# A change to a kernel

A Trainium2 kernel in raw Bass. Each change is traced through the code before it is run; then its result is given, and at the end why.

## The inputs

From the reference program:

~~~python
kernel_name = 'mk_lm_tower_d1_tok_ids768_r4_ff0b1b'
~~~

The reference program's inputs, by name, type and shape:

~~~text
x: int32 [8, 256]
L0_tok_emb: float32 [8000, 192]
L0_tok_Wq: float32 [192, 768]
L0_tok_bq: float32 [768]
L0_tok_Wk: float32 [192, 768]
L0_tok_bk: float32 [768]
L0_tok_Wv: float32 [192, 768]
L0_tok_bv: float32 [768]
L0_tok_Wo: float32 [768, 192]
L0_tok_bo: float32 [192]
L0_tok_W1: float32 [192, 768]
L0_tok_b1: float32 [768]
L0_tok_W2: float32 [768, 192]
L0_tok_b2: float32 [192]
L0_tok_ln1_w: float32 [256, 192]
L0_tok_ln1_b: float32 [256, 192]
L0_tok_ln2_w: float32 [256, 192]
L0_tok_ln2_b: float32 [256, 192]
L0_attn_qkv_w: float32 [576, 192]
L0_attn_qkv_b: float32 [576]
L0_attn_proj_w: float32 [192, 192]
L0_attn_proj_b: float32 [192]
L0_attn_q_norm_w: float32 [16]
L0_attn_k_norm_w: float32 [16]
L0_ffn_gamma_in: float32 [192]
L0_ffn_slots1: float32 [8, 16, 192]
L0_ffn_gamma2: float32 [8, 192]
L0_ffn_w_slot2: float32 [8, 192, 768]
L0_ffn_w1: float32 [8, 4, 192, 1024]
L0_ffn_b1: float32 [8, 4, 1024]
L0_ffn_w2: float32 [8, 4, 512, 192]
L0_ffn_b2: float32 [8, 4, 192]
~~~

## The kernel

This version passes the check below. Parts that the changes do not touch are left out, as marked.

~~~python
from contextlib import ExitStack
import numpy as np
import concourse.bass as bass
from concourse import mybir
ALU = mybir.AluOpType
ACT = mybir.ActivationFunctionType
AX = mybir.AxisListType
F32 = mybir.dt.float32
BF16 = mybir.dt.bfloat16
U32 = mybir.dt.uint32
P = 128
BATCH, SEQ, DIM = 8, 256, 192
# ... lines 13 to 17 left out
HC = TOK_HID // P
HEADS, HDIM = 12, 16
QUADS, QH = 3, 4
SUM = HDIM
GROUP = 64
GPS = SEQ // GROUP
# ... lines 24 to 26 left out
HID = 512
REST = DIM - P
BUFS = 8
# ... lines 30 to 32 left out
ROWS = 4
# ... lines 34 to 50 left out
class Shared:
    def __init__(self):
        self.t = {}
        self.own, self.before = [], []
# ... lines 55 to 57 left out
        self.before, self.before_scope = self.own, self.own_scope
        self.own, self.own_scope = [], ExitStack()
    def stage_semaphore(self, semaphore):
# ... lines 61 to 66 left out
def fold_weights(nc, g):
    g.next_stage()
    with ExitStack() as ctx:
        sb = lambda name, shape, dt=F32: ctx.enter_context(nc.sbuf_tensor(name, shape, dt))
        sem = lambda name: g.stage_semaphore(nc.semaphore(name))
# ... lines 72 to 76 left out
        w2 = sb("w2", [P, HC, DIM])
# ... lines 78 to 85 left out
        loaded_qk = sem("loaded_qk")
        loaded_v = sem("loaded_v")
        loaded_1 = sem("loaded_1")
        loaded_bias = sem("loaded_bias")
        loaded_slots = sem("loaded_slots")
        zeroed = sem("zeroed")
        row_set = sem("row_set")
        folded = sem("folded")
        slots_squared = sem("slots_squared")
        slots_logged = sem("slots_logged")
        slots_rooted = sem("slots_rooted")
        slots_normed = sem("slots_normed")
        slots_turned = sem("slots_turned")
        ident_zeroed = sem("ident_zeroed")
        masks_zeroed = sem("masks_zeroed")
# ... lines 101 to 144 left out
        def _(act):
            act.dma_start(wk_t[:, :, :], g.d["wk_t"]).then_inc(loaded_qk, 16)
            act.dma_start(wo[:, :, :], g.d["wo"]).then_inc(loaded_v, 16)
            act.dma_start(w2[:, :, :], g.d["w2"]).then_inc(loaded_1, 16)
# ... lines 149 to 160 left out
        def _(pe):
# ... lines 162 to 170 left out
            for n, (lhs, rhs, loaded) in enumerate(((wv_t, wo, loaded_v), (w1_t, w2, loaded_1))):
# ... lines 172 to 179 left out
                for c in range(2):
                    bank = g.ps[2 + 2 * n + c]
                    for j in range(HC):
                        last = nc.tensor.matmul(bank[0:AUG, 0:DIM], lhs[:, j, c * HALF:c * HALF + AUG],
                                                rhs[:, j, :], start=(j == 0), stop=(c == 0 and j == HC - 1))
                    if c == 1:
                        last = nc.tensor.matmul(bank[0:AUG, 0:DIM], last_row[:, :], tail_bias[:, n, :],
# ... lines 187 to 214 left out
def keep_busy(nc, g, bank, count):
    for _ in range(count):
        nc.tensor.matmul(g.ps[bank][:, 0:P], g.ident[:, :], g.ident[:, :], start=True, stop=True)
def token_mixer(nc, g):
    g.next_stage()
    with ExitStack() as ctx:
        def sb(name, shape, dt=F32):
            return [ctx.enter_context(nc.sbuf_tensor(f"{name}{s}", shape, dt)) for s in range(WIDE)]
        sem = lambda name: g.stage_semaphore(nc.semaphore(name))
# ... lines 224 to 226 left out
        value = sb("value", [P, TPS, DIM])
# ... lines 228 to 234 left out
        one = lambda name, shape: ctx.enter_context(nc.sbuf_tensor(name, shape, F32))
# ... lines 236 to 240 left out
        tok = {n: sem("tok_" + n) for n in (
            "placed", "turned", "turned_kept", "keys", "keys_kept", "values", "values_kept", "scores",
            "maxed", "exped", "inverted", "probs_turned", "probs_kept", "mixed", "added", "stats1",
            "stats2", "squared", "stats3", "stats_summed", "stats_kept", "var_ready", "logged", "rooted",
            "weighted", "normed", "fed", "gelued", "weight_made", "preset",
            "qk_preset", "zero_summed")}
        def at(i, s, per=1, n=1):
# ... lines 248 to 263 left out
        def _(pool):
# ... lines 265 to 289 left out
            def place(i):
                for s in range(WIDE):
                    pool.wait_ge(tok["added"], 3 * WIDE * (i - 1) + 2 * (s + 1))
                    nc.gpsimd.nop(nofuse=True)
                    nc.gpsimd.tensor_tensor(placed[s][:, :, :], g.h[:, ds(TPS * (WIDE * i + s), TPS), :],
                                            g.t["pos"], ALU.add).then_inc(tok["placed"], 1)
# ... lines 296 to 299 left out
        def _(pe):
            pe.wait_ge(g.consts_set, 2)
            def turn(i, ahead):
                for s in range(WIDE):
                    pe.wait_ge(tok["placed"], at(i, s))
                    if ahead:
                        pe.wait_ge(tok["gelued"], WIDE * (i - 1) + s + 1)
# ... lines 307 to 312 left out
            def body(i, more):
# ... lines 314 to 350 left out
                for s in range(WIDE):
                    pe.wait_ge(tok["probs_kept"], at(i, s))
                    for t in range(TPS):
                        for m in range(TPS):
                            last = nc.tensor.matmul(
                                g.ps[2 * s + 1][:, t * DIM:(t + 1) * DIM], prob_t[s][:, m, t * P:(t + 1) * P],
                                value[s][:, m, :], start=(m == 0), stop=(m == TPS - 1))
                    last.then_inc(tok["mixed"], 1)
# ... lines 359 to 388 left out
        def _(act):
            act.wait_ge(g.consts_set, 2)
            def turned_copy(i, s, which, bank):
                act.wait_ge(tok["turned"], nth(i, s, which))
                nc.scalar.copy(g.xt[s][0:HALF, :, :], g.ps[bank][0:HALF, :].rearrange("p (c n) -> p c n", c=2)
# ... lines 394 to 402 left out
            def body(i, more):
                for s in range(WIDE):
                    act.wait_ge(tok["values"], at(i, s))
                    nc.scalar.copy(value[s][:, :, :],
# ... lines 407 to 418 left out
                for s in range(WIDE):
                    act.wait_ge(tok["fed"], at(i, s))
                    nc.scalar.activation(f_out[s][:, :, :],
                                         g.ps[2 * s][:, 0:TPS * DIM].rearrange("p (t n) -> p t n", t=TPS),
                                         ACT.Gelu).then_inc(tok["gelued"], 1)
# ... lines 424 to 434 left out
        def _(dve):
            dve.wait_ge(g.gathered, 16 * TILES)
            dve.wait_ge(g.mixer_operands_loaded, 16 * len(MIXER_OPERANDS))
            def added(i, which, s):
                return 3 * WIDE * i + (2 * WIDE + s + 1 if which else 2 * (s + 1))
            def sums(s, added):
                dve.wait_ge(tok["added"], added)
                for t in range(TPS):
                    nc.vector.bn_stats(bn[s][:, t, :], y[s][:, t, :]).then_inc(tok["stats1"], 1)
            def stats(i, which):
# ... lines 445 to 452 left out
                nc.vector.tensor_tensor(stat[:, :, 1], stat[:, :, 1], mean_sq[:, :], ALU.add
                                        ).then_inc(tok["stats3"], 1)
            def norm(i, which, weight, bias, out):
# ... lines 456 to 465 left out
                for s in range(WIDE + 1):
# ... lines 467 to 472 left out
                    if s:
                        dve.wait_ge(tok["weighted"], nth(i, s - 1, which))
                        nc.vector.scalar_tensor_tensor(out=out(s - 1), in0=y[s - 1][:, :, :],
                                                       scalar=rstd[:, s - 1:s], in1=bias, op0=ALU.mult, op1=ALU.add
                                                       ).then_inc(tok["normed"], 1)
            for s in range(WIDE):
                nc.vector.tensor_tensor(placed[s][:, :, :], g.h[:, s * TPS:(s + 1) * TPS, :], g.t["pos"], ALU.add
                                        ).then_inc(tok["placed"], 1)
            with dve.Fori(0, BATCH // WIDE) as i:
# ... lines 482 to 486 left out
                for s in range(WIDE):
                    dve.wait_ge(tok["scores"], at(i, s))
                    nc.vector.tensor_reduce(neg_max[s][:, :],
                                            g.ps[2 * s + 1][:, :].rearrange("p (t n) -> p t n", t=TPS),
                                            AX.X, ALU.max, negate=True).then_inc(tok["maxed"], 1)
# ... lines 492 to 498 left out
                for s in range(WIDE):
                    if s:
                        sums(s - 1, added(i, 0, s - 1))
                    dve.wait_ge(tok["mixed"], at(i, s))
                    dve.wait_ge(tok["inverted"], at(i, s))
                    for t in range(TPS):
                        nc.vector.scalar_tensor_tensor(
                            out=y[s][:, t, :], in0=g.ps[2 * s + 1][:, t * DIM:(t + 1) * DIM],
                            scalar=inv_sum[s][:, t:t + 1], in1=placed[s][:, t, :], op0=ALU.mult, op1=ALU.add
                            ).then_inc(tok["added"], 1)
                sums(WIDE - 1, added(i, 0, WIDE - 1))
                stats(i, 0)
                norm(i, 0, g.t["ln_w1"], g.t["ln_b1"], lambda s: y[s][:, :, :])
                for s in range(WIDE):
                    dve.wait_ge(tok["gelued"], at(i, s))
                    nc.vector.tensor_tensor(y[s][:, :, :], y[s][:, :, :], f_out[s][:, :, :], ALU.add
                                            ).then_inc(tok["added"], 1)
                    if s:
                        sums(s - 1, added(i, 1, s - 1))
                sums(WIDE - 1, added(i, 1, WIDE - 1))
# ... lines 519 to 521 left out
def attention(nc, g):
    g.next_stage()
    QK = 2 * TPS * HEADS
    with ExitStack() as ctx:
        sb = lambda name, shape, dt=F32: ctx.enter_context(nc.sbuf_tensor(name, shape, dt))
        sem = lambda name: g.stage_semaphore(nc.semaphore("att_" + name))
# ... lines 528 to 543 left out
        mixed = sb("att_mixed", [P, TPS, HEADS, HDIM])
        mixed_t = g.xt[2]
        S = {n: sem(n) for n in (
# ... lines 547 to 549 left out
            "max_scored", "maxed", "max_turned", "max_kept", "scored", "half_exped", "exped", "mixed", "out_kept",
            "out_turned", "inverted", "divided", "mixed_turned", "mixed_kept", "projected", "added",
            "out_stats", "out_mean_var", "out_logged", "out_rooted", "out_centred", "tokens_made")}
        block = ctx.enter_context(nc.Block())
        MAXES, SCORES, OUT, FRONT = (0, 1), (2, 3), (4, 5), (6, 7)
        flat = lambda a, b: g.psum[:, a:b, :].rearrange("p b n -> p (b n)")
# ... lines 556 to 560 left out
        def quad_cols(n, t, w, quad):
            first = (2 * t + w) * HEADS + quad * QH
            return g.qk[n % 2][:, first:first + QH, :].rearrange("p h d -> p (h d)")
# ... lines 564 to 567 left out
        def _(pe):
# ... lines 569 to 580 left out
            def features(cols, half):
                for t in range(TPS):
                    if half:
                        rows = slice(t * GROUP, (t + 1) * GROUP)
                        last = nc.tensor.matmul(g.ps[FRONT[t]][:, 0:cols.stop - cols.start], x_t[rows, 1, :],
                                                g.t["qkv_w"][rows, 1, cols], start=False, stop=True)
# ... lines 587 to 590 left out
            def make_qk(n):
# ... lines 592 to 594 left out
                features(slice(0, 2 * DIM), half=False)
            def make_qk_rest(n):
                features(slice(0, 2 * DIM), half=True).then_inc(S["qk_made"], 1)
            def make_v(n):
                pe.wait_ge(S["qk_kept"], 2 * n + 2)
                features(slice(2 * DIM, 3 * DIM), half=False)
            def make_v_rest(n):
                features(slice(2 * DIM, 3 * DIM), half=True).then_inc(S["v_made"], 1)
# ... lines 603 to 619 left out
            def scores_and_maxima(score, best):
# ... lines 621 to 637 left out
                for half in range(TPS):
                    if best:
                        for hh in range(2):
                            row = 32 * (2 * bu + hh)
                            last_best = nc.tensor.matmul(
                                g.ps[MAXES[hh]][:, half * SEQ:(half + 1) * SEQ],
                                g.qk_t[bn_ % 2][row:row + HDIM, bq, 0, half * P:(half + 1) * P],
                                g.qk_t[bn_ % 2][row:row + HDIM, bq, 1, :], start=True, stop=True)
                    if score:
                        for hh in range(2):
                            row = 32 * (2 * u + hh)
                            last_score = nc.tensor.matmul(
                                g.ps[SCORES[hh]][:, half * SEQ:(half + 1) * SEQ],
                                g.qk_t[n % 2][row:row + HDIM + 1, q, 1, half * P:(half + 1) * P],
# ... lines 652 to 665 left out
            def mix(n, q):
# ... lines 667 to 671 left out
                if q == 2 and n:
                    pe.wait_ge(S["added"], n)
                bank = g.ps[OUT[q // 2]]
                for m in range(TPS):
                    for j in range(QH):
                        last = nc.tensor.matmul(
                            bank[32 * j:32 * j + 32, (q % 2) * SEQ:(q % 2 + 1) * SEQ],
                            val[n % 2][:, m, QH * q + j, :], prob[j // 2][:, j % 2, m, :],
                            start=(m == 0), stop=(m == TPS - 1))
                last.then_inc(S["mixed"], 1)
# ... lines 682 to 688 left out
            def turn_mixed(n):
                pe.wait_ge(S["divided"], n + 1)
                flat_mixed = mixed[:, :, :, :].rearrange("p t h d -> p t (h d)")
# ... lines 692 to 706 left out
            def warm(n, first, last):
                if n == 0 and first:
                    keep_busy(nc, g, OUT[1], first)
# ... lines 710 to 787 left out
        def _(act):
# ... lines 789 to 816 left out
            def keep_v(n):
                act.wait_ge(S["v_made"], n + 1)
                nc.scalar.copy(val[n % 2][:, :, :, 0:HDIM],
                               g.psum[:, FRONT[0]:FRONT[1] + 1, 0:DIM].rearrange("p t (h d) -> p t h d", d=HDIM)
# ... lines 821 to 825 left out
            def expo(n, q, u):
                act.wait_ge(S["scored"], 2 * (QUADS * n + q) + u + 1)
                if n or q:
                    act.wait_ge(S["mixed"], QUADS * n + q)
# ... lines 830 to 836 left out
            def keep_out(n):
                act.wait_ge(S["mixed"], QUADS * n + QUADS)
# ... lines 839 to 844 left out
            def root_out(n):
                cols = slice(n * TPS, (n + 1) * TPS)
# ... lines 847 to 899 left out
        def _(dve):
# ... lines 901 to 916 left out
            def sum_squares(n):
# ... lines 918 to 920 left out
                nc.vector.tensor_reduce(ss[:, :], sq[:, :, :].rearrange("p t (g d) -> p (t g) d", d=HDIM),
                                        AX.X, ALU.add).then_inc(S["summed"], 1)
# ... lines 923 to 939 left out
            def row_max(n, q, u):
                dve.wait_ge(S["max_scored"], 2 * (QUADS * n + q) + u + 1)
                first = QH * q + 2 * u
                to = g.qk[n % 2][:, :, HDIM].rearrange("p (t w h) -> p w h t", t=TPS, w=2)[:, 0, first:first + 2, :]
                nc.vector.tensor_reduce(to, flat(MAXES[0], MAXES[1] + 1).rearrange("p (h t n) -> p h t n", h=2, n=SEQ),
                                        AX.X, ALU.max, negate=True).then_inc(S["maxed"], 1)
# ... lines 946 to 948 left out
            def divide(n):
                by_head = g.psum[:, OUT[0]:OUT[1] + 1, 0:QUADS * P].rearrange("p t (h c) -> p t h c", c=32)
# ... lines 951 to 957 left out
                nc.vector.tensor_tensor(mixed[:, :, :, :], by_head[:, :, :, 0:HDIM],
                                        inv[:, :, :].unsqueeze(3).broadcast_to((P, TPS, HEADS, HDIM)), ALU.mult
                                        ).then_inc(S["divided"], 1)
            def add(n):
                dve.wait_ge(S["projected"], n + 1)
                state = g.h[:, TPS * n:TPS * (n + 1), :]
                nc.vector.tensor_tensor(state, state,
                                        g.ps[OUT[1]][:, 0:TPS * DIM].rearrange("p (t d) -> p t d", t=TPS), ALU.add
                                        ).then_inc(S["added"], 1)
            def out_stats(n):
                dve.wait_ge(S["added"], n + 1)
# ... lines 969 to 974 left out
            def body(n):
# ... lines 976 to 996 left out
                if prev:
                    add(n - 1)
# ... lines 999 to 1010 left out
            add(BATCH - 1)
# ... lines 1012 to 1048 left out
def first_slots(nc, g):
    g.next_stage()
    with ExitStack() as ctx:
        def sb(name, shape, count):
            return [ctx.enter_context(nc.sbuf_tensor(f"fs_{name}{s}", shape, F32)) for s in range(count)]
        sem = lambda name: g.stage_semaphore(nc.semaphore("fs_" + name))
        one = lambda name, shape: ctx.enter_context(nc.sbuf_tensor("fs_" + name, shape, F32))
# ... lines 1056 to 1071 left out
        S = {n: sem(n) for n in (
            "centred", "weighted", "turned", "kept", "logits",
# ... lines 1074 to 1079 left out
        FEATS = lambda t: slice(1 + t * DIM, 1 + (t + 1) * DIM)
        AND_ONE = lambda t: slice(t * (DIM + 1), (t + 1) * (DIM + 1))
        def slots_of(gr):
            t = gr // 2
            first = t * (DIM + 1) + 1 - t
            return g.ps[SLOTS[gr % 2]][:, first:first + DIM]
        def chunks(t):
            return ((slice(0, P), 2 * t), (slice(0, REST) if t == 0 else slice(REST, P), 1))
        block = ctx.enter_context(nc.Block())
        @block.tensor
        def _(pe):
            def turn(n):
                if n >= NX:
                    pe.wait_ge(S["weighted"], n - NX + 1)
                if n in (1, 2):
                    pe.wait_ge(S["kept"], n)
# ... lines 1096 to 1101 left out
            def logits(n):
                pe.wait_ge(S["kept"], n + 1)
                if n >= 2:
                    pe.wait_ge(S["comb_exped"], TPS * (n - 1))
                for part in range(2):
                    for to_slots in (True, False):
                        for t in range(TPS):
                            rows, c = chunks(t)[part]
                            of_x, of_phi = x_t[n % 2][rows, c, :], g.phi_t[rows, c, :]
                            lhs, rhs = (of_phi, of_x) if to_slots else (of_x, of_phi)
                            first = 0 if to_slots else P
                            last = nc.tensor.matmul(g.ps[LOGITS(n)[t]][:, first:first + P], lhs, rhs,
                                                    start=(part == 0 and to_slots), stop=(part == 1),
                                                    skip_group_check=True)
                last.then_inc(S["logits"], 1)
            def turn_comb(n):
                pe.wait_ge(S["combined"], n + 1)
                pe.wait_ge(S["kept"], min(n + 4, BATCH))
# ... lines 1120 to 1123 left out
            def turn_disp(n):
                pe.wait_ge(S["disp_exped"], GPS * (n + 1))
                pe.wait_ge(S["kept"], min(n + 3, BATCH))
# ... lines 1127 to 1132 left out
            def make_slots(n):
# ... lines 1134 to 1136 left out
                for t in range(TPS):
                    for half in range(2):
                        rows = slice(GROUP * half, GROUP * (half + 1))
                        last = nc.tensor.matmul(g.ps[SLOTS[half]][:, AND_ONE(t)], disp[n % 2][rows, t, :],
                                                x[n % NX][rows, AND_ONE(t)], start=True, stop=True)
# ... lines 1142 to 1151 left out
            def turn_means(n):
                pe.wait_ge(S["mean_rows_kept"], n + 1)
                for c in range(2):
                    last = nc.tensor.transpose(g.ps[MEANS][:, 2 * P + c * P:2 * P + (c + 1) * P],
                                               mean_rows[n % 2][:, c * REST:c * REST + P], g.ident[:, :])
# ... lines 1157 to 1183 left out
        def _(act):
            act.wait_ge(g.consts_set, 2)
            def keep(n):
                act.wait_ge(S["turned"], n + 1)
                if n >= 2:
                    act.wait_ge(S["logits"], n - 1)
                nc.scalar.copy(x_t[n % 2][:, :, :], g.ps[TURN][:, 0:3 * P].rearrange("p (c n) -> p c n", c=3)
                               ).then_inc(S["kept"], 1)
            def disp_exp(n):
# ... lines 1193 to 1195 left out
                for gr in range(GPS):
                    t, half = gr // 2, gr % 2
                    nc.scalar.activation(disp_t[n % 2][:, gr * GROUP:(gr + 1) * GROUP],
                                         g.ps[LOGITS(n)[t]][:, half * GROUP:(half + 1) * GROUP], ACT.Exp,
                                         bias=neg_slot[:, n, t, half:half + 1]).then_inc(S["disp_exped"], 1)
# ... lines 1201 to 1227 left out
            keep(0)
            keep(1)
            for n in range(BATCH + 2):
                if n < BATCH:
                    disp_exp(n)
                if n + 2 < BATCH:
                    keep(n + 2)
# ... lines 1235 to 1242 left out
        def _(dve):
            def maxima(n):
                dve.wait_ge(S["logits"], n + 1)
                both = g.psum[:, LOGITS(n)[0]:LOGITS(n)[1] + 1, :]
                nc.vector.tensor_reduce(neg_slot[:, n, :, :], both[:, :, 0:P].rearrange("p t (h n) -> p t h n", h=2),
                                        AX.X, ALU.max, negate=True).then_inc(S["maxed"], 1)
                nc.vector.tensor_reduce(neg_tok[:, n, :], both[:, :, P:2 * P],
                                        AX.X, ALU.max, negate=True).then_inc(S["maxed"], 1)
# ... lines 1251 to 1269 left out
            def keep_means(n):
                dve.wait_ge(S["means_turned"], n + 1)
                for c, to, of in ((0, slice(0, P), slice(0, P)), (1, slice(REST, P), slice(REST, P)),
                                  (1, slice(0, REST), slice(REST, P))):
# ... lines 1274 to 1325 left out
def load_expert(sp, g, n):
    b = n % BUFS
    sp.dma_start(g.w1[b][:, :], g.d["w1"][n // E2, n % E2]).then_inc(g.w1_loaded[b], 16)
    sp.dma_start(g.w2[b][:, :, :], g.d["w2e"][n // E2, n % E2]).then_inc(g.w2_loaded[b], 16)
def second_slots(nc, g):
    g.next_stage()
    with ExitStack() as ctx:
        def sb(name, shape, count):
            return [ctx.enter_context(nc.sbuf_tensor(f"ss_{name}{s}", shape, F32)) for s in range(count)]
        sem = lambda name: g.stage_semaphore(nc.semaphore("ss_" + name))
        one = lambda name: ctx.enter_context(nc.sbuf_tensor("ss_" + name, [P, E1, E2], F32))
# ... lines 1337 to 1339 left out
        S = {n: sem(n) for n in ("made", "squared", "logged", "rooted", "normed", "turned", "kept_v", "kept_s")}
# ... lines 1341 to 1343 left out
        def parts(k, c):
            cols = slice(k * E2 * MEAN, (k + 1) * E2 * MEAN)
            for part, to, of, odd in ((0, slice(0, P), slice(0, P), 0),
                                      (1, slice(REST, P), slice(0, REST), 1)) if c == 0 else (
                                     (2, slice(0, P), slice(0, P), 1), (1, slice(0, REST), slice(REST, P), 0)):
                yield (g.se2_t[to, part, :, cols].rearrange("p q (e m) -> p e q m", e=E2),
# ... lines 1350 to 1352 left out
        def _(sp):
            for k in range(SLOT_BUFS, E1):
                sp.wait_ge(S["made"], k - SLOT_BUFS + 1)
# ... lines 1356 to 1358 left out
        def _(pe):
            def make(k):
# ... lines 1361 to 1368 left out
                for b, part in ((0, slice(0, REST)), (1, slice(REST, P))):
                    last = nc.tensor.matmul(g.ps[MADE(k) + b][:, 0:COLS], means[part, 1, :],
                                            weight[part, 2 * COLS:3 * COLS], start=False, stop=True)
                last.then_inc(S["made"], 1)
            def turn(k):
# ... lines 1374 to 1376 left out
                for c in range(2):
                    for e in range(E2):
                        last = nc.tensor.transpose(g.ps[TURN[c]][:, e * P:(e + 1) * P],
                                                   se[k % 2][:, e, c * REST:c * REST + P], g.ident[:, :])
# ... lines 1381 to 1390 left out
        def _(act):
            def root(k):
                act.wait_ge(S["made"], k + 1)
# ... lines 1394 to 1402 left out
            def keep(k):
                act.wait_ge(S["turned"], k + 1)
                for out, of in parts(k, 1):
                    nc.scalar.copy(out, of).then_inc(S["kept_s"], 1)
            for k in range(E1 + 2):
                if k < E1:
                    root(k)
                if k >= 2:
                    keep(k - 2)
        @block.vector
        def _(dve):
            def norm(k):
# ... lines 1415 to 1417 left out
                nc.vector.tensor_tensor(
                    se[k % 2][:, :, :].rearrange("p (b e) d -> p b e d", b=2),
                    g.psum[:, MADE(k):MADE(k) + 2, 0:COLS].rearrange("p b (e d) -> p b e d", e=2),
                    factor[:, k, :].rearrange("p (b e) -> p b e", b=2).unsqueeze(3).broadcast_to((P, 2, 2, DIM)),
                    ALU.mult).then_inc(S["normed"], 1)
            def keep(k):
                dve.wait_ge(S["turned"], k + 1)
                for out, of in parts(k, 0):
                    nc.vector.tensor_copy(out, of).then_inc(S["kept_v"], 1)
            for k in range(E1 + 1):
                if k < E1:
                    norm(k)
                if k >= 1:
                    keep(k - 1)
def second_dispatch(nc, g):
    g.next_stage()
    with ExitStack() as ctx:
        def sb(name, shape, dt=F32):
            return [ctx.enter_context(nc.sbuf_tensor(f"sd_{name}{s}", shape, dt)) for s in range(W)]
        sem = lambda name: g.stage_semaphore(nc.semaphore("sd_" + name))
        one = lambda name: ctx.enter_context(nc.sbuf_tensor("sd_" + name, [P, BATCH, GPS], F32))
# ... lines 1439 to 1446 left out
        S = {n: sem(n) for n in (
# ... lines 1448 to 1452 left out
        cols4 = lambda bank: bank.rearrange("p (g n) -> p g n", g=GPS)
# ... lines 1454 to 1458 left out
        def _(pe):
            def turn_yn(n):
# ... lines 1461 to 1463 left out
                for q in range(PAIRS):
                    for c in range(3):
                        first = (3 * q + c) * P
                        last = nc.tensor.transpose(g.ps[TURN[q]][:, c * P:(c + 1) * P], flat[:, first:first + P],
                                                   g.ident[:, :])
                last.then_inc(S["yn_turned"], 1)
            def make_logits(n):
# ... lines 1471 to 1473 left out
                for q in range(PAIRS):
                    for odd in range(2):
                        nc.tensor.matmul(g.ps[LOGITS[odd]][:, q * P:(q + 1) * P], yn_t[n % W][:, q, 2 * odd, :],
                                         g.se2_t[:, 2 * odd, n * PAIRS + q, :], start=(q == 0), stop=False,
                                         skip_group_check=True)
                for q in range(PAIRS):
                    for odd, part in ((0, slice(0, REST)), (1, slice(REST, P))):
                        last = nc.tensor.matmul(g.ps[LOGITS[odd]][:, q * P:(q + 1) * P], yn_t[n % W][part, q, 1, :],
                                                g.se2_t[part, 1, n * PAIRS + q, :], start=False, stop=True,
                                                skip_group_check=True)
# ... lines 1484 to 1506 left out
            def make_inputs(n):
# ... lines 1508 to 1513 left out
                for gr in range(GPS):
                    for rows in (slice(0, REST), slice(REST, P)):
                        last = nc.tensor.matmul(g.ps[INPUTS[1]][rows, gr * P:(gr + 1) * P],
# ... lines 1517 to 1538 left out
        def inputs(n, c):
            out = g.slots2_t[:, c, :, :, n * GPS:(n + 1) * GPS]
# ... lines 1541 to 1577 left out
                if n + 1 < BATCH:
                    keep_yn(n + 1)
                row_exp(n)
                col_exp(n)
                if n:
                    keep_inputs(n - 1)
            keep_disp(BATCH - 1)
            keep_inputs(BATCH - 1)
        @block.vector
        def _(dve):
            def keep_yn(n):
                dve.wait_ge(S["yn_turned"], n + 1)
                if n >= W:
                    dve.wait_ge(S["logits_made"], n - W + 1)
                nc.vector.tensor_copy(yn_t[n % W][:, 1, :, :], g.ps[TURN[1]][:, 0:3 * P].rearrange("p (c n) -> p c n", c=3)).then_inc(S["yn_kept_v"], 1)
            def mask(n):
                dve.wait_ge(S["logits_made"], n + 1)
                if n >= W:
                    dve.wait_ge(S["row_exped"], GPS * (n - W + 1))
                    dve.wait_ge(S["logits_turned"], n - W + 1)
                nc.vector.tensor_tensor(logits[n % W][:, :, :].rearrange("p (q o) n -> p o q n", o=2),
                                        g.psum[:, LOGITS[0]:LOGITS[1] + 1, 0:PAIRS * P].rearrange(
                                            "p o (q n) -> p o q n", q=PAIRS),
                                        g.block_mask[:, :].unsqueeze(1).unsqueeze(1).broadcast_to((P, 2, PAIRS, P)),
                                        ALU.add
                                        ).then_inc(S["masked"], 1)
                dve.wait_ge(S["masked"], n + 1)
                nc.vector.tensor_reduce(neg_row[:, n, :], logits[n % W][:, :, :], AX.X, ALU.max, negate=True
                                        ).then_inc(S["row_maxed"], 1)
            def col_max(n):
                dve.wait_ge(S["logits_turned"], n + 1)
                nc.vector.tensor_reduce(neg_col[:, n, :], cols4(g.ps[SHARED]), AX.X, ALU.max, negate=True
                                        ).then_inc(S["col_maxed"], 1)
            def invert_row(n):
                dve.wait_ge(S["row_exped"], GPS * (n + 1))
                nc.vector.reciprocal(inv_row[:, n, :], sum_row[:, n, :]).then_inc(S["row_inverted"], 1)
            def dispatch(n):
                dve.wait_ge(S["col_exped"], GPS * (n + 1))
                nc.vector.reciprocal(inv_col[:, n, :], sum_col[:, n, :]).then_inc(S["col_inverted"], 1)
                dve.wait_ge(S["col_inverted"], n + 1)
                nc.vector.tensor_tensor(disp_t[n % W][:, :, :], disp_t[n % W][:, :, :],
                                        inv_col[:, n, :].unsqueeze(2).broadcast_to((P, GPS, P)), ALU.mult
                                        ).then_inc(S["dispatched"], 1)
            def keep_inputs(n):
                dve.wait_ge(S["inputs_made"], n + 1)
                out, of = inputs(n, 0)
                nc.vector.tensor_copy(out, of).then_inc(S["inputs_kept_v"], 1)
            def keep_weights(n):
                dve.wait_ge(S["weights_made"], n + 1)
                nc.vector.tensor_copy(g.mix_t[:, n * SEQ:(n + 1) * SEQ], g.ps[WEIGHTS][:, 0:SEQ]
                                      ).then_inc(S["weights_kept"], 1)
            keep_yn(0)
            for n in range(BATCH):
                mask(n)
                if n + 1 < BATCH:
                    keep_yn(n + 1)
                col_max(n)
                invert_row(n)
                if n:
                    keep_inputs(n - 1)
                dispatch(n)
                keep_weights(n)
            keep_inputs(BATCH - 1)
        @block.gpsimd
        def _(pool):
            for n in range(BATCH):
                pool.wait_ge(S["row_inverted"], n + 1)
                part = g.comb_t[:, n * SEQ:(n + 1) * SEQ].rearrange("p (g n) -> p g n", g=GPS)
                nc.gpsimd.tensor_tensor(part, part, inv_row[:, n, :].unsqueeze(2).broadcast_to((P, GPS, GROUP)),
                                        ALU.mult).then_inc(S["comb_scaled"], 1)
def experts(nc, g):
    g.next_stage()
    HB = HID // P
    N = E1 * E2
    with ExitStack() as ctx:
        def sb(name, shape, dt=F32):
            return [ctx.enter_context(nc.sbuf_tensor(f"ex_{name}{u}", shape, dt)) for u in range(2)]
        sem = lambda name: g.stage_semaphore(nc.semaphore("ex_" + name))
        gelu = sb("gelu", [P, HID])
        act_t = sb("act_t", [P, HID])
        rows = [ctx.enter_context(nc.sbuf_tensor(f"ex_rows{u}", [P, DIM], F32)) for u in range(ROWS)]
        g.w1 += [ctx.enter_context(nc.sbuf_tensor(f"w1_{b}", [P, 3 * HID], F32)) for b in range(EARLY, BUFS)]
        g.w2 += [ctx.enter_context(nc.sbuf_tensor(f"w2_{b}", [P, HID // P, DIM], F32)) for b in range(EARLY, BUFS)]
# ... lines 1661 to 1672 stand in the diff
                if n + 1 < N:
                    early(n + 1)
                late(n)
        def move_rows(eng, n, members):
            for m in members:
                eng.dma_start(g.yn[n * MEAN + m:n * MEAN + m + 1, :, :],
                              rows[n % ROWS][m * NGROUPS:(m + 1) * NGROUPS, :]).then_inc(moved, 16)
        @block.sync
        def _(sp):
            for n in range(EARLY, BUFS):
                load_expert(sp, g, n)
            g.clear_before(sp)
            for n in range(BUFS, N):
                sp.wait_ge(S["made"], n - BUFS + 1)
                load_expert(sp, g, n)
            for n in range(LAST, N):
                sp.wait_ge(S["kept"], n + 1)
                move_rows(sp, n, range(0, MEAN // 2))
            for count, n in enumerate(by_bank):
                sp.wait_ge(S["added"], count + 1)
                sp.dma_start(g.out[:, n * TPS:(n + 1) * TPS, :], g.h[:, n * TPS:(n + 1) * TPS, :]).then_inc(stored, 16)
            sp.wait_ge(stored, 16 * BATCH)
        @block.tensor
        def _(pe):
            def hidden(n):
                e = n % BUFS
                x = g.slots2_t[:, :, n, :, :].rearrange("p c m g -> p c (m g)")
                pe.wait_ge(g.w1_loaded[e], 16 * (n // BUFS + 1))
# ... lines 1701 to 1717 stand in the diff
                pe.wait_ge(S["acted"], HB * (n + 1))
                pe.wait_ge(g.w2_loaded[e], 16 * (n // BUFS + 1))
# ... lines 1720 to 1727 stand in the diff
                    r0, t = GROUP * (gr % 2), gr // 2
                    cols = slice(n * SEQ + gr * GROUP, n * SEQ + (gr + 1) * GROUP)
                    last = nc.tensor.matmul(g.ps[n][r0:r0 + GROUP, t * DIM:(t + 1) * DIM], g.mix_t[:, cols], moving(gr),
                                            start=(first and t == 0), stop=not first, skip_group_check=True)
# ... lines 1732 to 1743 stand in the diff
                mix(n, lambda gr: g.t["b2"], True)
            pe.wait_ge(gathered, 16 * (E1 - 1))
            pe.wait_ge(moved, 16 * MEAN * E2)
            for n in by_bank:
                mix(n, lambda gr: g.yn[:, n * GPS + gr, :], False).then_inc(S["mixed"], 1)
        @block.scalar
        def _(act):
            def gate(n):
                act.wait_ge(S["hidden"], n + 1)
                if n >= 2:
                    act.wait_ge(S["acted"], HB * (n - 1))
                for j in range(HB):
                    nc.scalar.activation(gelu[n % 2][:, j * P:(j + 1) * P], gate_bank(n)[:, j * P:(j + 1) * P],
                                         ACT.Gelu_apprx_tanh, bias=g.t["b1"][:, n, HB + j:HB + j + 1]
                                         ).then_inc(S["gelued"], 1)
            def store(n):
                act.wait_ge(S["kept"], n + 1)
                if n >= LAST:
                    move_rows(act, n, range(MEAN // 2, MEAN))
                else:
                    act.dma_start(g.scratch[n // E2, n % E2], rows[n % ROWS][:, :]).then_inc(written[n % ROWS], 16)
            pipeline(gate, store)
        @block.vector
        def _(dve):
            def activate(n):
                if n >= 2:
                    dve.wait_ge(S["made"], n - 1)
                for j in range(HB):
                    dve.wait_ge(S["gelued"], HB * n + j + 1)
                    nc.vector.scalar_tensor_tensor(
                        out=act_t[n % 2][:, j * P:(j + 1) * P], in0=value_bank(n)[:, j * P:(j + 1) * P],
                        scalar=g.t["b1"][:, n, j:j + 1], in1=gelu[n % 2][:, j * P:(j + 1) * P],
                        op0=ALU.add, op1=ALU.mult).then_inc(S["acted"], 1)
            def keep(n):
# ... lines 1778 to 1784 stand in the diff
                state = g.h[:, n * TPS:(n + 1) * TPS, :]
                nc.vector.tensor_tensor(state, state, g.ps[n][:, 0:TPS * DIM].rearrange("p (t d) -> p t d", t=TPS),
                                        ALU.add).then_inc(S["added"], 1)
        @block.gpsimd
        def _(pool):
            for k in range(E1 - 1):
                for u in range(ROWS):
                    pool.wait_ge(written[u], 16 * (k + 1))
                pool.dma_start(g.yn[k * S1:(k + 1) * S1, :, :],
                               g.scratch[k].rearrange("e (m g) d -> (e m) g d", m=MEAN)).then_inc(gathered, 16)
            pool.wait_ge(gathered, 16 * (E1 - 1))
def tower(nc, d, out):
    g = Shared()
    g.d, g.out = d, out
    with ExitStack() as ctx:
        sb = lambda name, shape, dt=F32: ctx.enter_context(nc.sbuf_tensor(name, shape, dt))
        sem = lambda name: ctx.enter_context(nc.semaphore(name))
        g.psum = ctx.enter_context(nc.psum_tensor("banks", [P, 8, 512], F32))
        g.ps = [g.psum[:, n, :] for n in range(8)]
        g.h = sb("h", [P, TILES, DIM])
        g.ident = sb("ident", [P, P])
        g.average = sb("average", [P, P // MEAN])
        g.block_mask = sb("block_mask", [P, P])
        g.eps5, g.eps6, g.rms_eps, g.eps_norms, g.eps_dim = (
            sb(name, [P, 1]) for name in ("eps5", "eps6", "rms_eps", "eps_norms", "eps_dim"))
        g.phi_t = sb("phi_t", [P, 3, P])
        g.centred = [sb(f"centred{s}", [P, TPS, DIM]) for s in range(2)]
        g.tokens = [sb(f"tokens{s}", [P, TPS * (DIM + 1)]) for s in range(NX)]
        g.out_mv, g.out_factor = sb("out_mv", [P, TILES, 2]), sb("out_factor", [P, TILES])
        g.w1 = [sb(f"w1_{b}", [P, 3 * HID]) for b in range(EARLY)]
        g.w2 = [sb(f"w2_{b}", [P, HID // P, DIM]) for b in range(EARLY)]
        g.w1_loaded = [sem(f"w1_loaded{b}") for b in range(BUFS)]
        g.w2_loaded = [sem(f"w2_loaded{b}") for b in range(BUFS)]
        g.scratch = nc.dram_tensor("rows_scratch", (E1, E2, P, DIM), F32, kind="Internal").ap()
        g.mixer_operands_loaded = sem("mixer_operands_loaded")
        g.ids_loaded, g.gathered, g.operands_loaded = sem("ids_loaded"), sem("gathered"), sem("operands_loaded")
        g.ident_made, g.masks_made, g.consts_set = sem("ident_made"), sem("masks_made"), sem("consts_set")
        g.qkv_bias_set = sem("qkv_bias_set")
        g.folds_ready, g.ones_set = sem("folds_ready"), sem("ones_set")
        def operands(scope, names):
            for n in names:
                g.t[n] = scope.enter_context(nc.sbuf_tensor(n + "_sb", list(d[n].shape), F32))[
                    tuple(slice(None) for _ in d[n].shape)]
        operands(ctx, MOE_OPERANDS)
        with ExitStack() as front:
            fsb = lambda name, shape, dt=F32: front.enter_context(nc.sbuf_tensor(name, shape, dt))
            for name, cols in zip(BIASED_OPERANDS, (DIM,)):
                g.t[name] = fsb(name + "_sb", [AUG, 2, cols])
            operands(front, MIXER_OPERANDS)
            operands(front, FRONT_OPERANDS)
            g.ids = fsb("ids", [P, TILES], U32)
            g.mean_all = fsb("mean_all", [P, P])
            g.xt = [fsb(f"xt{s}", [AUG, 2, SEQ]) for s in range(WIDE)]
            g.qk_fold = fsb("qk_fold", [AUG, 2, DIM + 1])
            g.vo_fold = fsb("vo_fold", [AUG, 2, DIM])
            g.mlp_fold = fsb("mlp_fold", [AUG, 2, DIM])
            g.qk = [fsb(f"qk{s}", [P, 2 * TPS * HEADS, 32]) for s in range(2)]
            g.qk_t = [fsb(f"qk_t{s}", [P, QUADS, 2, SEQ]) for s in range(2)]
            g.val = [fsb(f"val{s}", [P, TPS, HEADS, 32]) for s in range(2)]
            g.qk_weight = fsb("qk_weight", [P, HDIM])
            fold_weights(nc, g)
            token_mixer(nc, g)
            attention(nc, g)
        g.yn = sb("yn_all", [P, NGROUPS, DIM])
        g.w_slot2 = [sb(f"w_slot2_{s}", [P, 3 * E2 * DIM // 2]) for s in range(SLOT_BUFS)]
        g.w_slot2_loaded = [sem(f"w_slot2_loaded{s}") for s in range(SLOT_BUFS)]
        g.comb_t = sb("comb_t", [P, BATCH * SEQ])
        g.means_t = sb("means_t", [P, 2, E1, NGROUPS, MEAN])
        first_slots(nc, g)
        g.slots2_t = sb("slots2_t", [P, 2, E1 * E2, MEAN, NGROUPS])
        g.mix_t = sb("mix_t", [P, BATCH * SEQ])
        with ExitStack() as second:
            g.se2_t = second.enter_context(nc.sbuf_tensor("se2_t", [P, 3, NGROUPS // 2, P], F32))
            second_slots(nc, g)
            second_dispatch(nc, g)
        experts(nc, g)
def layouts(inputs):
    f = lambda n: np.asarray(inputs[n])
    cat, c = np.concatenate, np.ascontiguousarray
    def halves(w):
        return c(w.reshape(2, HALF, -1).transpose(1, 0, 2))
    def hidden(w, b):
        return c(cat([w, b[None]], 0).T.reshape(HC, P, DIM + 1).transpose(1, 0, 2))
# ... lines 1868 to 1871 left out
    w1 = f("L0_ffn_w1")
    ws = f("L0_ffn_w_slot2")
    wq = f("L0_attn_qkv_w").T
    d = {
        "ids": c(f("x").reshape(TILES, P).T).view(np.uint32),
        "emb": c(f("L0_tok_emb")),
        "wq_t": hidden(f("L0_tok_Wq"), f("L0_tok_bq")),
        "wk_t": hidden(f("L0_tok_Wk"), f("L0_tok_bk")),
        "wv_t": hidden(f("L0_tok_Wv"), f("L0_tok_bv")),
        "w1_t": hidden(f("L0_tok_W1"), f("L0_tok_b1")),
        "wo": hid_rows(f("L0_tok_Wo")),
        "w2": hid_rows(f("L0_tok_W2")),
# ... lines 1884 to 1887 left out
        "qkv_w": c(np.stack([wq[:P], cat([wq[P:], wq[:REST]], 0), wq[REST:]], 1)),
# ... lines 1889 to 1896 left out
        "w1": c(cat([w1[:, :, :P, :], cat([w1[:, :, P:, HID:], w1[:, :, P:, :HID]], 2)], 3)),
        "b1": c(f("L0_ffn_b1").reshape(E1 * E2, 2 * HID // P, P).transpose(2, 0, 1)),
        "w2e": c(f("L0_ffn_w2").reshape(E1, E2, HID // P, P, DIM).transpose(0, 1, 3, 2, 4)),
# ... lines 1900 to 1913 left out
~~~

## The check

Each version is built for the chip and then run in the instruction-level simulator with its race detector on. The run must end, and the outputs must be finite and agree with the reference within bounds. A version can fail by a data race, a semaphore race, a deadlock, NaN or inf, wrong values, a read of memory that it has not written, or a refusal by the build. The simulator fills memory that was never written with NaN and refuses most reads of bytes that still belong to an earlier tile. The race detector takes semaphore waits and drains, with what follows from them, as order. Queue order serves between TensorE's matmuls and transposes, except in the row-tile case below; on another engine it does not order a compute instruction's write after an earlier compute instruction's read, whatever the distance. It also counts as data races, when nothing orders them, two engines on one PSUM bank and 32-partition quadrant, reads included; two matmuls from different row tiles of one tiling mode into one bank and quadrant; and two Pool instructions in which different Q7 cores both read or both write the same 16 partitions, the cores being counted from each operand's start partition. A wait on an engine's compute instruction covers its earlier compute instructions. Most reads of SBUF or PSUM bytes last written under another tensor's name are refused, padding included.

## Change 1, to the kernel above

~~~diff
--- before.py
+++ after.py
@@ -1661,12 +1661,12 @@
         S = {n: sem(n) for n in ("hidden", "gelued", "acted", "made", "kept", "mixed", "added")}
         moved, stored = sem("moved"), sem("stored")
         LAST = N - E2
-        by_bank = (3, 7, 0, 1, 2, 4, 5, 6)
+        by_bank = tuple(range(BATCH))
         written = [sem(f"written{u}") for u in range(ROWS)]
         gathered = sem("gathered")
         block = ctx.enter_context(nc.Block())
         gate_bank, value_bank, out_bank = (lambda n: g.ps[4 * (n % 2)], lambda n: g.ps[4 * (n % 2) + 1],
-                                           lambda n: g.ps[4 * (n % 2) + 2])
+                                           lambda n, half: g.ps[4 * (n % 2) + 2 + half])
         def pipeline(early, late):
             early(0)
             for n in range(N):
@@ -1701,17 +1701,20 @@
                 if n >= 2:
                     pe.wait_ge(S["gelued"], HB * (n - 1))
                     pe.wait_ge(S["acted"], HB * (n - 1))
-                for bank, first in ((gate_bank(n), HID), (value_bank(n), 0)):
-                    for j in range(HB):
-                        nc.tensor.matmul(bank[:, j * P:(j + 1) * P],
-                                         g.w1[e][:, first + j * P:first + (j + 1) * P], x[:, 0, :],
-                                         start=(j == 0), stop=False, skip_group_check=True)
+                gate, value = gate_bank(n), value_bank(n)
+                def product(bank, half, chunk, first, j, start, stop):
+                    rows = slice(half * REST, (half + 1) * REST)
+                    return nc.tensor.matmul(bank[:, j * P:(j + 1) * P], g.w1[e][rows, first + j * P:first + (j + 1) * P],
+                                            x[rows, chunk, :], start=start, stop=stop, skip_group_check=True)
                 for j in range(HB):
-                    for bank, part in ((gate_bank(n), slice(0, REST)), (value_bank(n), slice(REST, P))):
-                        last = nc.tensor.matmul(bank[:, j * P:(j + 1) * P],
-                                                g.w1[e][part, 2 * HID + j * P:2 * HID + (j + 1) * P],
-                                                x[part, 1, :], start=False, stop=True,
-                                                skip_group_check=True)
+                    product(gate, 0, 0, HID, j, j == 0, False)
+                    product(value, 1, 0, 0, j, j == 0, False)
+                for j in range(HB):
+                    product(gate, 0, 1, 2 * HID, j, False, False)
+                    product(value, 1, 1, 2 * HID, j, False, False)
+                for j in range(HB):
+                    product(gate, 1, 0, HID, j, False, True)
+                    last = product(value, 0, 0, 0, j, False, True)
                 last.then_inc(S["hidden"], 1)
             def output(n):
                 e = n % BUFS
@@ -1720,8 +1723,10 @@
                 if n >= 2:
                     pe.wait_ge(S["kept"], n - 1)
                 for j in range(HB):
-                    last = nc.tensor.matmul(out_bank(n)[:, 0:DIM], act_t[n % 2][:, j * P:(j + 1) * P],
-                                            g.w2[e][:, j, :], start=(j == 0), stop=(j == HB - 1))
+                    for half in range(2):
+                        rows = slice(half * REST, (half + 1) * REST)
+                        last = nc.tensor.matmul(out_bank(n, half)[:, 0:DIM], act_t[n % 2][rows, j * P:(j + 1) * P],
+                                                g.w2[e][rows, j, :], start=(j == 0), stop=(j == HB - 1))
                 last.then_inc(S["made"], 1)
             def mix(n, moving, first):
                 for gr in range(GPS):
@@ -1732,12 +1737,12 @@
                 return last
             pipeline(hidden, output)
             for n in by_bank:
-                if n in (0, 1):
+                if n == 0:
                     pe.wait_ge(S["gelued"], HB * (N - 1))
                     pe.wait_ge(S["acted"], HB * (N - 1))
                 if n == 2:
                     pe.wait_ge(S["kept"], N - 1)
-                if n in (4, 5):
+                if n == 4:
                     pe.wait_ge(S["acted"], HB * N)
                 if n == 6:
                     pe.wait_ge(S["kept"], N)
@@ -1778,7 +1783,8 @@
                 dve.wait_ge(S["made"], n + 1)
                 if n >= ROWS:
                     dve.wait_ge(written[n % ROWS], 16 * (n // ROWS))
-                nc.vector.tensor_copy(rows[n % ROWS][:, :], out_bank(n)[:, 0:DIM]).then_inc(S["kept"], 1)
+                nc.vector.tensor_tensor(rows[n % ROWS][:, :], out_bank(n, 0)[:, 0:DIM], out_bank(n, 1)[:, 0:DIM],
+                                        ALU.add).then_inc(S["kept"], 1)
             pipeline(activate, keep)
             for count, n in enumerate(by_bank):
                 dve.wait_ge(S["mixed"], count + 1)
~~~

### Trace

1. Hunks in diff order.
 - `by_bank` becomes 0..7; `out_bank(n, half)` is bank `4*(n%2)+2+half`, so banks 2, 3 for even n and 6, 7 for odd n.
 - `hidden`: the K=128 products into the gate bank (0 or 4) and value bank (1 or 5) are split into K=64 products on partitions 0-63 or 64-127. `S["hidden"]` still rises once.
 - `output`: each j has two K=64 matmuls, half 0 into bank 2 or 6 and half 1 into bank 3 or 7. `S["made"]` rises once.
 - Closing mixes: waits before banks 0, 2, 4, 6 instead of 0, 1, 2, 4, 5, 6.
 - `keep`: `tensor_copy` becomes `tensor_tensor` ADD of the two output banks into `rows[n % ROWS]`.

2. Order of the closing mixes. Banks 3 and 7 were untouched by the pipeline before; now `keep` reads them. HB = 512/128 = 4. Is bank 3 free at its b2 mix? The wait at n == 2 is `S["kept"] >= N-1`, which counts keep(0)..keep(N-2). If N is even, keep(N-2) is the last reader of banks 2 and 3, and the PE queue has already passed that wait when n = 3 arrives. Banks 6 and 7 get `kept >= N`. Bank 1 follows the n == 0 waits `gelued` and `acted >= 4*(N-1)`, and bank 5 follows `acted >= 4*N`. For bank 4, every `acted` increment is preceded by `dve.wait_ge(S["gelued"], HB * n + j + 1)`, so the ScalarE reads are covered. E1 and E2 are set in left-out lines. `E2 * P` columns fit one 512-wide TURN bank and `norm(k)` splits E2 as 2 by 2, so E2 is 4 and N is even. This hunk is sound.

3. Does `by_bank` serve the later users consistently? The second mix loop, the DVE additions and the SP stores all walk the same tuple, the last two waiting for `count + 1`. The counts match.

4. Arithmetic of `hidden`. REST is 192-128 = 64. The host layout of w1 puts input rows 0-127 in columns 0..1023; columns 1024..1535 hold the remaining 64 inputs, for the gate on partitions 0-63 and for the value on 64-127. The gate gets (half 0, chunk 0, HID), (half 0, chunk 1, 2*HID) and (half 1, chunk 0, HID): 192 inputs in all. The value gets (half 1, chunk 0), (half 1, chunk 1) and (half 0, chunk 0): also 192. Both operands use the same `rows`, at start partitions 0 or 64, which are legal. The sums are complete.

5. Flags. In the first loop, j = 0 has start=True and clears the bank's written bits. Columns for j = 1..3 find clear bits and overwrite. The later loops accumulate. If executed in order, the values would be right.

6. Are those matmuls ordered? Take n = 0. Loops one and two write gate bank 0 from partitions 0-63, row tile 0, all 128 output partitions. The last such write is `product(gate, 0, 1, 2 * HID, 3, False, False)`. Next comes `product(value, 1, 1, 2 * HID, 3, False, False)` into bank 1 from row tile 64. Then `product(gate, 1, 0, HID, 0, False, True)` writes bank 0 from row tile 64. Both gate writes use 64-row, 128-column tiles, so it is one tiling mode. They touch bank 0 in all four quadrants, at columns 384-511 and 0-127. Different columns do not help, as the conflict is by bank and quadrant.

7. Could something between them order the pair? The three loops contain no `pe.wait_ge` and no drain; only the final `last` increments a semaphore. The Trainium skill's PSUM page states that different row tiles may not access one bank at the same time, that software must synchronise them, and that such writes raise a collision or give silently wrong sums. Queue order is taken as order between TensorE instructions only outside row tiles. The intervening value matmul sits in the second gate write's row tile, but it is likewise unordered against the first gate write. The pair stays unordered.

8. The value bank has the mirror case: bank 1 is written from row tile 64 by `product(value, 1, 1, 2 * HID, 3, ...)`, then from row tile 0 by `last = product(value, 0, 0, 0, 0, False, True)`, with one matmul between and no wait. For n = 1 the same pairs occur in banks 4 and 5, and so on through n = N-1. The old code used K=128 followed by a single 64-row tile per bank, so no bank met both 64-row tiles.

9. `output` for n = 0: half 0 goes only to bank 2 and half 1 only to bank 3. For n = 1 these are banks 6 and 7. Row tiles never share a bank here. Reuse two trips later waits on `S["kept"], n - 1`. The single `made` increment covers earlier PE instructions, both halves included. This part closes.

10. `keep`: `nc.vector.tensor_tensor(rows..., out_bank(n, 0)..., out_bank(n, 1)..., ALU.add)` has both tensor inputs in PSUM. The same skill page says that a VectorE instruction may take at most one tensor input from PSUM and that a second one is read as zeros with no error reported. On the chip the upper 64 rows of each 128-row hidden chunk would therefore drop out of every expert row. This is a second fault; its symptom as described is wrong values, and a builder refusal is possible but not stated.

11. Other engine pairs: `made` orders the PE writes of banks 2/3 before the DVE read, and `hidden` orders banks 0/1 before ScalarE and VectorE. Gate and value remain in separate banks for those two readers. The write to `rows` keeps its `written` wait for n >= ROWS, and `store` still waits on `kept`. No new SBUF is taken.

12. Weighing: the row-tile pair in step 6 is reached on expert 0, on every schedule, before `keep(0)` and long before any output comparison. The two-PSUM-input add comes later, and would come first only if the builder rejected it. The forecast is a data race: TensorE writes from row tiles 0 and 64 in gate bank 0.

Verdict before the run: it fails with a data race (chance of passing: 4 in 100).

### Result

The version was refused by the build.

~~~text
AssertionError: tensor_tensor: in0 and in1 cannot both be in PSUM; an instruction reads at most one non-scalar input from PSUM (copy one to SBUF first)
  line 1771, in experts: @block.vector
  line 1788, in _: pipeline(activate, keep)
  line 1675, in pipeline: late(n)
  line 1786, in keep: nc.vector.tensor_tensor(rows[n % ROWS][:, :], out_bank(n, 0)[:, 0:DIM], out_bank(n, 1)[:, 0:DIM],
~~~

## Trying a fix

Step 10 found this fault: line 1786's `tensor_tensor` in `keep` takes `out_bank(n, 0)` as in0 and `out_bank(n, 1)` as in1, both PSUM. Steps 6 to 8 name a second, hidden fault: unordered row tiles in `hidden`. One bank must pass through SBUF; `hidden` needs a wait.

~~~diff
--- before.py
+++ after.py
@@ -1659,5 +1659,6 @@
         g.w1 += [ctx.enter_context(nc.sbuf_tensor(f"w1_{b}", [P, 3 * HID], F32)) for b in range(EARLY, BUFS)]
         g.w2 += [ctx.enter_context(nc.sbuf_tensor(f"w2_{b}", [P, HID // P, DIM], F32)) for b in range(EARLY, BUFS)]
-        S = {n: sem(n) for n in ("hidden", "gelued", "acted", "made", "kept", "mixed", "added")}
+        S = {n: sem(n) for n in ("hidden", "gelued", "acted", "made", "kept", "mixed", "added",
+                                 "half_hidden", "half_kept")}
         moved, stored = sem("moved"), sem("stored")
         LAST = N - E2
@@ -1712,5 +1713,7 @@
                 for j in range(HB):
                     product(gate, 0, 1, 2 * HID, j, False, False)
-                    product(value, 1, 1, 2 * HID, j, False, False)
+                    last = product(value, 1, 1, 2 * HID, j, False, False)
+                last.then_inc(S["half_hidden"], 1)
+                pe.wait_ge(S["half_hidden"], n + 1)
                 for j in range(HB):
                     product(gate, 1, 0, HID, j, False, True)
@@ -1784,5 +1787,7 @@
                 if n >= ROWS:
                     dve.wait_ge(written[n % ROWS], 16 * (n // ROWS))
-                nc.vector.tensor_tensor(rows[n % ROWS][:, :], out_bank(n, 0)[:, 0:DIM], out_bank(n, 1)[:, 0:DIM],
+                nc.vector.tensor_copy(rows[n % ROWS][:, :], out_bank(n, 1)[:, 0:DIM]).then_inc(S["half_kept"], 1)
+                dve.wait_ge(S["half_kept"], n + 1)
+                nc.vector.tensor_tensor(rows[n % ROWS][:, :], out_bank(n, 0)[:, 0:DIM], rows[n % ROWS][:, :],
                                         ALU.add).then_inc(S["kept"], 1)
             pipeline(activate, keep)
~~~

The add now has one PSUM input, and `half_kept` orders the copy before it. `half_hidden` orders each bank's first row tile before its second; one increment covers both banks. `kept` covers both DVE reads. Both waits follow their own increments, so neither can deadlock. The risks are two more stage semaphores and a refusal of the interleaved groups in `output`; both seem small. Chance of passing: 88 in 100.

The patched version passed the check.

The run confirms that the patched version builds and passes; it was not run on a chip. The add's operand fault is cured. No run tested the `half_hidden` hunk alone, so its need is argued, not proven. "One bank must pass through SBUF" is false: one `tensor_reduce` can read two banks, as in `row_max`. Given up are overlap across PE's mid-`hidden` wait and the single-instruction `keep`.

## Why change 1 failed

The deciding rule is that a VectorE instruction takes at most one non-scalar input from PSUM. It comes from the build's assertion, and the Trainium skill's page on PSUM states the same limit for tensor inputs. The assertion is raised as the instruction is traced, so nothing is simulated. Before the change, `keep` was a `tensor_copy` with a single PSUM input, and one output bank held the whole sum, so nothing had to be joined.

On a chip. The build refuses this version, so no program exists and nothing reaches a chip.

The trace in hindsight. Step 10 quoted the right line and the right rule, then called a builder refusal "possible but not stated" and gave wrong values as the symptom. Step 12 ranked the row-tile race first because expert 0 reaches it before `keep(0)`. That compares places in a run that never starts. The check text says that each version is built and then run, so a refusal comes before any race, wherever its instruction stands in the loops.

The printed code was enough to find the breach. The check names a refusal by the build among the ways to fail, though it does not say which operands are refused. It was assumed, without a line to support it, that the builder would let this one through.

The row-tile argument of steps 6 to 8 fits the printed rules, and the `half_hidden` wait of the patched version supplies the order that it asks for, but no run shows that race. The input counts of step 4 and the bank waits of step 2 hold on recount.

To carry over. When a change gives a VectorE instruction two tensor inputs, check that at most one of them lies in PSUM, whichever banks they are in; a single input that spans two banks counts as one. A `tensor_tensor` that breaks this rule is refused by the build, ahead of any race in the same version.
